# A change to a kernel

A Trainium2 kernel in Tile for eight cores. Each change is traced through the code before it is run; then its result is given, and at the end why.

## The inputs

From the reference program:

~~~python
kernel_name = 'mk_recurrent_d1_jaxref_r4_3ddf59'
~~~

The reference program's inputs, by name, type and shape, before any split over the cores:

~~~text
L0_attn_hidden_states: bfloat16 [4, 1024, 256]
L0_attn_attn_norm_w: bfloat16 [256]
L0_attn_Wq: bfloat16 [256, 1024]
L0_attn_Wk: bfloat16 [256, 1024]
L0_attn_Wv: bfloat16 [256, 1024]
L0_attn_Wo: bfloat16 [1024, 256]
L0_attn_attn_out_norm_w: bfloat16 [128]
L0_attn_mlp_norm_w: bfloat16 [256]
L0_attn_Wgate: bfloat16 [256, 1024]
L0_attn_Wup: bfloat16 [256, 1024]
L0_attn_Wdown: bfloat16 [1024, 256]
L0_ffn_w_gate: bfloat16 [704, 256]
L0_ffn_w_up: bfloat16 [704, 256]
L0_ffn_w_down: bfloat16 [256, 704]
~~~

## The kernel

This version passes the check below.

~~~python
from concourse import mybir, bass
from concourse.libnrt import PhysicalAddress, get_dma_mask_from_physical, logical_to_physical_core_id
from concourse.masks import make_identity
F32, BF, F16, I32, I16 = (mybir.dt.float32, mybir.dt.bfloat16, mybir.dt.float16,
                          mybir.dt.int32, mybir.dt.int16)
A = mybir.AluOpType
F = mybir.ActivationFunctionType
AX = mybir.AxisListType
P = 128
D = 256
H = 8
INTER = 1024
FI = 704
NC = 8
EPS = 1e-5
SHIFT = 1.0 - 2.0 ** -22
NWARM = 12
NB2, NS1 = 2, 4
WCOLS = 2 * 88 + 2 * 88 + 6 * 32
def input_shard_spec():
    all8 = ("core_a", "core_b", "hbm")
    return {
        "L0_attn_hidden_states": (("core_a", "core_b"), "hbm", None),
        "L0_ffn_w_gate": (all8, None),
        "L0_ffn_w_up": (all8, None),
        "L0_ffn_w_down": (all8, None),
    }
class Plan:
    LAT = {"PE": 0, "DVE": 130, "ACT": 100, "POOL": 130, "NET": 0}
    CROSS = 170
    def __init__(self, bufs):
        self.bufs = bufs
        self.units = {}
        self.users = {}
    def add(self, name, engines, fn, deps=(), take=None, use=(), bias=0):
        assert name not in self.units, name
        for d in deps:
            assert d in self.units, (name, d)
        self.units[name] = dict(engines=engines, fn=fn, deps=list(deps), take=take, bias=bias)
        for b in list(use) + ([take[1]] if take else []):
            self.users.setdefault(b, []).append(name)
    def order(self):
        U = self.units
        succ = {n: [] for n in U}
        for n, u in U.items():
            for d in u["deps"]:
                succ[d].append(n)
        tail = {}
        for n in reversed(list(U)):
            u = U[n]
            tail[n] = min(u["engines"].values()) + max([tail[s] + 150 for s in succ[n]], default=0) + u["bias"]
        fin, eng_of, start = {}, {}, {}
        free = {}
        taken = {t: [] for t in self.bufs}
        left = set(U)
        waiting = {n: len(u["deps"]) for n, u in U.items()}
        ready = [n for n in U if not waiting[n]]
        def earliest(n, e):
            t = free.get(e, 0)
            for d in U[n]["deps"]:
                lat = self.LAT[e] if eng_of[d] == e else (0 if eng_of[d] == "NET" else self.CROSS)
                t = max(t, fin[d] + lat)
            if U[n]["take"]:
                tag = U[n]["take"][0]
                k = len(taken[tag]) - self.bufs[tag]
                if k >= 0:
                    for w in self.users[taken[tag][k]]:
                        if w not in fin:
                            return None
                        t = max(t, fin[w] + (0 if eng_of[w] == e else self.CROSS))
            return t
        while left:
            best = None
            for n in ready:
                for e, d in U[n]["engines"].items():
                    t = earliest(n, e)
                    if t is None:
                        continue
                    alt = 0
                    if len(U[n]["engines"]) > 1:
                        alt = d - min(U[n]["engines"].values())
                    key = (t + 0.3 * alt, -tail[n])
                    if best is None or key < best[0]:
                        best = (key, n, e, t, d)
            assert best, ("stuck", sorted(ready), {t: v[-4:] for t, v in taken.items()})
            _, n, e, t, d = best
            start[n], fin[n], eng_of[n] = t, t + d, e
            if e == "NET":
                pass
            else:
                free[e] = t + d
            if U[n]["take"]:
                taken[U[n]["take"][0]].append(U[n]["take"][1])
            left.discard(n)
            ready.remove(n)
            for s in succ[n]:
                waiting[s] -= 1
                if not waiting[s]:
                    ready.append(s)
        self.start, self.fin, self.eng_of = start, fin, eng_of
        seq = sorted(U, key=lambda n: start[n])
        return seq
    def emit(self):
        for n in self.order():
            fn = self.units[n]["fn"]
            if fn is not None:
                fn(self.eng_of[n])
def kernel(tc, ins, outs):
    nc = tc.nc
    V, S, G, T = nc.vector, nc.scalar, nc.gpsimd, nc.tensor
    E = mybir.EngineType
    x = ins["L0_attn_hidden_states"][:].flatten_outer_dims()
    out = outs[0][:].flatten_outer_dims()
    groups = [list(range(NC))]
    with (
        tc.sbuf_pool(name="c", bufs=1) as c,
        tc.sbuf_pool(name="w2", bufs=2) as w2,
        tc.psum_pool(name="pb", bufs=NB2) as pb,
        tc.psum_pool(name="ps", bufs=NS1) as ps,
        tc.manual_schedule(engines={E.PE, E.Activation, E.DVE, E.Pool}),
    ):
        xo = c.tile([P, 4, D], BF, name="xo")
        wr = c.tile([P, 768], BF, name="wr")
        nw = c.tile([P, 5], BF, name="nw")
        nc.sync.dma_start(out=xo[:], in_=x.rearrange("(a p) d -> p a d", p=P))
        def load_w(name, k, n):
            t = c.tile([P, k, n], BF, name=name.replace("L0_attn_", ""))
            nc.sync.dma_start(out=t[:], in_=ins[name][:, :].rearrange("(k p) n -> p k n", p=P))
            return t
        G.memset(wr[:].bitcast(I32), 0)
        wd_in = ins["L0_ffn_w_down"]
        nc.scalar.dma_start(out=wr[0:88, 0:256], in_=ins["L0_ffn_w_gate"][:, :])
        nc.scalar.dma_start(out=wr[0:88, 256:512], in_=ins["L0_ffn_w_up"][:, :])
        for g in range(4):
            nc.sync.dma_start(out=wr[32 * g:32 * g + 32, 512:640], in_=wd_in[:, 128 * g:128 * g + 128])
        nc.sync.dma_start(out=wr[0:32, 640:768], in_=wd_in[:, 512:640])
        nc.sync.dma_start(out=wr[32:64, 640:704], in_=wd_in[:, 640:704])
        nc.scalar.dma_start(out=nw[:, 0:2], in_=ins["L0_attn_attn_norm_w"][:].rearrange("(k p) -> p k", p=P))
        wv = load_w("L0_attn_Wv", 2, 1024)
        wk = load_w("L0_attn_Wk", 2, 1024)
        wq = load_w("L0_attn_Wq", 2, 1024)
        nc.scalar.dma_start(out=nw[:, 2:4], in_=ins["L0_attn_mlp_norm_w"][:].rearrange("(k p) -> p k", p=P))
        nc.scalar.dma_start(out=nw[:, 4:5], in_=ins["L0_attn_attn_out_norm_w"][:].rearrange("(k p) -> p k", p=P))
        wo = load_w("L0_attn_Wo", 8, 256)
        wg = load_w("L0_attn_Wgate", 2, 1024)
        wu = load_w("L0_attn_Wup", 2, 1024)
        wdn = load_w("L0_attn_Wdown", 8, 256)
        every = c.tile([P, NC, WCOLS], F16, name="every")
        sall = c.tile([P, 1024], BF, name="sall")
        allo = c.tile([P, 4, NC, D], BF, name="allo")
        with tc.collective(replica_groups=groups, shared_outs=[every[:], sall[:], allo[:]], sems=6) as cc:
            ones = c.tile([P, 1], BF, name="ones")
            V.memset(ones[:], 1.0)
            warm = c.tile([P, 512], BF, name="warm")
            V.memset(warm[:].bitcast(I32), 0)
            sil = c.tile([P, 1], F32, name="sil")
            S.activation(sil[:], ones[:], F.Silu)
            idb = c.tile([P, P], BF, name="idb")
            make_identity(nc, idb[:])
            idh = c.tile([P, P], F16, name="idh")
            G.tensor_copy(idh[:], idb[:])
            tri = c.tile([P, P], BF, name="tri")
            G.memset(tri[:], 1.0)
            G.affine_select(out=tri[:], in_=tri[:], pattern=[[1, P]], compare_op=A.is_ge, fill=0.0,
                            base=0, channel_multiplier=-1)
            sel = c.tile([P, 2], F32, name="sel")
            V.memset(sel[:, 0:1], 0.0)
            V.memset(sel[:, 1:2], 1.0)
            pid_v = nc.vector.partition_id()
            half_v = pid_v % 2
            mask = c.tile([P, 1], F32, name="mask")
            V.tensor_copy(mask[:], sel[:, bass.ds(half_v, 1)])
            nwf = c.tile([P, 5], F32, name="nwf")
            pwm = ps.tile([P, 512], F32, name="s1")
            for i in range(NWARM):
                T.matmul(pwm[:], warm[:, 0:P], warm[:], start=True, stop=True)
            def ct(name, shape, dt):
                return c.tile([P] + shape, dt, name=name)
            hb, dx, hT = ct("hb", [4, D], BF), ct("dx", [4, D], F32), ct("hT", [2, 512], BF)
            st, mv = ct("st_ln", [4, 6], F32), ct("mv_ln", [4, 2], F32)
            ve, rc, nm = ct("ve_ln", [2, 4], F32), ct("rc_ln", [2, 4], F32), ct("nm", [4], F32)
            rstd = rc[:, 0, :]
            qT, kT, vt = ct("qT", [H, 512], BF), ct("kT", [H, 512], BF), ct("vt", [4, 1024], BF)
            wq4, xq, mine = ct("wq4", [768], F16), ct("xq", [4, D], F16), ct("mine", [WCOLS], F16)
            xqT = ct("xqT", [2, 512], F16)
            sts = [ct(f"st{a}", [1024], BF) for a in range(4)]
            attn = [ct(f"attn{a}", [H, P], BF) for a in range(4)]
            gact, x1, u = ct("gact", [4, D], F32), ct("x1", [4, D], F32), ct("u", [4, D], F32)
            ss2, r2 = ct("ss2", [4], F32), ct("r2", [4], F32)
            ssq, rr, rb = ct("ssq", [4, H], F32), ct("rr", [4, H], F32), ct("rb", [4, H], BF)
            h2b, h2T, act = hb, hT, kT
            mineo, sp = ct("mineo", [4, D], BF), ct("sp", [1024], BF)
            sc = [sp, sts[0], sts[1], sts[2]]
            B_ = {}
            plan = Plan({"b2": NB2, "s1": NS1, "kt": 2, "hj": 2, "sg": 2, "ht": 2, "hm": 2, "hq": 2, "hqT": 2,
                         "ham": 4, "sq": 2, "Rs": 2, "on": 2, "sm": 2, "sx": 2})
            U = plan.add
            def ts(a):
                return slice(a * P, (a + 1) * P)
            def pe(cols):
                return {"PE": cols * 0.5}
            def copy(e, dst, src, scale=None):
                if e == "ACT":
                    S.activation(dst, src, F.Copy, **({} if scale is None else {"scale": scale}))
                elif e == "DVE":
                    if scale is None:
                        V.tensor_copy(dst, src)
                    else:
                        V.tensor_scalar(dst, src, scale, None, A.mult)
                else:
                    G.tensor_copy(dst, src)
            def p2p(target, dst, src, sem):
                for arm in tc.SwitchCoreId([E.Pool], n=256):
                    r = arm.logical % 8
                    slot = arm.node_id_4 & 1
                    me, to = (logical_to_physical_core_id(arm.logical - r + i, slot, trn_type="TRN2") for i in (r, target(r)))
                    pa = PhysicalAddress.from_phys(to)
                    cc.remote_dma(dst(r), src, remote_sem=sem, pid=pa.pnc, routing_id=pa.rid,
                                  dma_engine_mask=get_dma_mask_from_physical(me, to))
            def tt(e, *args):
                (V if e == "DVE" else G).tensor_tensor(*args)
            def newton(tag, src, dst, n, dep, pool):
                y, t = pool.tile([P, n], F32, name=f"ny_{tag}"), pool.tile([P, n], F32, name=f"nt_{tag}")
                U(f"{tag}.0", {"DVE": 75}, lambda e: V.tensor_scalar(y[:].bitcast(I32), src.bitcast(I32), -0.5, float(0x5F3759DF), A.mult, A.add), dep)
                for i in range(2):
                    U(f"{tag}.{3 * i + 1}", {"DVE": 80}, lambda e: V.scalar_tensor_tensor(t[:], src, -0.5, y[:], A.mult, A.mult), [f"{tag}.{3 * i}"])
                    U(f"{tag}.{3 * i + 2}", {"DVE": 80}, lambda e: V.tensor_tensor(t[:], t[:], y[:], A.mult), [f"{tag}.{3 * i + 1}"])
                    U(f"{tag}.{3 * i + 3}", {"DVE": 80}, lambda e, i=i: V.scalar_tensor_tensor(dst if i == 1 else y[:], t[:], 1.5, y[:], A.add, A.mult), [f"{tag}.{3 * i + 2}"])
                return f"{tag}.6"
            for n, t in (("xo", 2900), ("wr", 5300), ("wv", 7400), ("wk", 9000), ("wq", 10600), ("wo", 13000), ("wg", 14500),
                         ("wu", 16000), ("wdn", 17500), ("nw", 4500)):
                U(n, {"NET": t}, None)
            for a in range(4):
                U(f"bs{a}", {"DVE": 335}, lambda e, a=a: V.bn_stats(st[:, a, :], xo[:, a, :]), ["xo"])
            for a in range(4):
                U(f"ba{a}", {"DVE": 75}, lambda e, a=a: V.bn_aggr(mv[:, a, :], st[:, a, :]), [f"bs{a}"])
            ba = [f"ba{a}" for a in range(4)]
            U("ve1", {"DVE": 71}, lambda e: V.tensor_scalar(ve[:, 1, :], mv[:, :, 1], 1.0 + EPS, EPS * EPS, A.mult, A.add), ba)
            U("ve0", {"DVE": 71}, lambda e: V.tensor_scalar(ve[:, 0, :], mv[:, :, 1], EPS, None, A.add), ba)
            U("nm", {"DVE": 71}, lambda e: V.tensor_scalar(nm[:], mv[:, :, 0], -1.0, None, A.mult), ba)
            for a in range(4):
                U(f"dx{a}", {"ACT": 450}, lambda e, a=a: S.activation(dx[:, a, :], xo[:, a, :], F.Identity, bias=nm[:, a:a + 1]), ["nm"])
            rcd = newton("ln", ve[:].rearrange("p a b -> p (a b)"), rc[:].rearrange("p a b -> p (a b)"), 8, ["ve0", "ve1"], c)
            U("nwf0", {"DVE": 70}, lambda e: V.tensor_copy(nwf[:], nw[:]), ["nw"])
            for a in range(4):
                U(f"hb{a}", {"DVE": 256}, lambda e, a=a: V.tensor_scalar(hb[:, a, :], xo[:, a, :], mv[:, a, 0:1], rc[:, 1, a:a + 1], A.subtract, A.mult), [rcd])
            for b in range(2):
                def f(e, b=b):
                    B_["pt", b] = pt = ps.tile([P, 2, 2, P], BF, name="s1")
                    for j in range(2):
                        for k in range(2):
                            T.transpose(pt[:, k, j, :], hb[:, 2 * b + j, k * P:(k + 1) * P], idb[:])
                U(f"hTt{b}", pe(512), f, [f"hb{2 * b}", f"hb{2 * b + 1}"], take=("s1", f"pt{b}"))
                for k in range(2):
                    U(f"hT{b}{k}", {"ACT": 310, "DVE": 260}, lambda e, b=b, k=k: copy(e, hT[:, k, b * 256:(b + 1) * 256], B_["pt", b][:, k].rearrange("p a t -> p (a t)"), nwf[:, k:k + 1]),
                      [f"hTt{b}", "nwf0"], use=[f"pt{b}"])
            hTd = [["hT00", "hT01"], ["hT10", "hT11"]]
            def quant(tag, nb, src, dst, rst, dep):
                am, iv = ct(f"am_{tag}", [nb], F32), ct(f"iv_{tag}", [nb], F32)
                t, m = ct(f"qt_{tag}", [nb, 16], F32), ct(f"qm_{tag}", [nb, 16], F32)
                n = nb * 16
                U(f"{tag}am", {"DVE": 70 + n * 1.04}, lambda e: V.tensor_reduce(am[:], src, AX.X, A.max, apply_absolute_value=True), dep)
                d = [f"{tag}am"]
                if rst is not None:
                    g = am[:].rearrange("p (a b) -> p a b", b=16), iv[:].rearrange("p (a b) -> p a b", b=16)
                    U(f"{tag}ar", {"DVE": 110}, lambda e: V.tensor_tensor(g[0], g[0], rst, A.mult), d + [rcd])
                    d = [f"{tag}ar"]
                U(f"{tag}as", {"DVE": 95}, lambda e: V.tensor_scalar(am[:], am[:], 1.0 / 6.0, 1e-12, A.mult, A.max), d)
                U(f"{tag}rc", {"DVE": 50 + 6.5 * nb}, lambda e: V.reciprocal(iv[:], am[:]), [f"{tag}as"])
                if rst is not None:
                    U(f"{tag}iv", {"DVE": 110}, lambda e: V.scalar_tensor_tensor(g[1], g[1], SHIFT, rst, A.mult, A.mult), [f"{tag}rc"])
                else:
                    U(f"{tag}iv", {"DVE": 95}, lambda e: V.tensor_scalar(iv[:], iv[:], SHIFT, None, A.mult), [f"{tag}rc"])
                two = {"DVE": 70 + 1.04 * n, "POOL": 60 + 2.2 * n}
                bc = lambda v: v[:].unsqueeze(2).to_broadcast([P, nb, 16])
                U(f"{tag}t", two, lambda e: tt(e, t[:], src, bc(iv), A.mult), [f"{tag}iv"])
                U(f"{tag}m1", {"DVE": 70 + 0.52 * n}, lambda e: V.tensor_scalar(m[:].bitcast(I32), t[:].bitcast(I32), 0x7F800000, None, A.bitwise_and), [f"{tag}t"])
                U(f"{tag}m2", {"DVE": 70 + 0.52 * n}, lambda e: V.tensor_scalar(m[:], m[:], 1.0, 1.5 * 2.0 ** 22, A.max, A.mult), [f"{tag}m1"])
                U(f"{tag}p", two, lambda e: tt(e, t[:], t[:], m[:], A.add), [f"{tag}m2"])
                U(f"{tag}s", two, lambda e: tt(e, t[:], t[:], m[:], A.subtract), [f"{tag}p"])
                U(f"{tag}q", two, lambda e: tt(e, dst, t[:], bc(am), A.mult), [f"{tag}s"])
                return f"{tag}q"
            wqd = []
            for i in range(2):
                s = slice(384 * i, 384 * i + 384)
                wqd.append(quant(f"w{i}", 24, wr[:, s].rearrange("p (b k) -> p b k", k=16), wq4[:, s].rearrange("p (b k) -> p b k", k=16), None, ["wr"]))
                def f(e, i=i):
                    B_["pw", i] = pw = ps.tile([P, 3, P], F16, name="s1")
                    for j in range(3):
                        T.transpose(pw[:, j, :], wq4[:, (3 * i + j) * P:(3 * i + j + 1) * P], idh[:])
                U(f"wT{i}", pe(384), f, [wqd[-1]], take=("s1", f"pw{i}"))
            U("mi0", {"DVE": 200, "ACT": 280}, lambda e: copy(e, mine[:, 0:264].rearrange("p (a r) -> p a r", a=3), B_["pw", 0][:, :, 0:88]), ["wT0"], use=["pw0"])
            U("mi1", {"DVE": 120, "ACT": 130}, lambda e: copy(e, mine[:, 264:352], B_["pw", 1][:, 0, 0:88]), ["wT1"], use=["pw1"])
            U("mi2", {"DVE": 165, "ACT": 220}, lambda e: copy(e, mine[:, 352:544], B_["pw", 1][:, 1:3, :].rearrange("p a r -> p (a r)")[:, 0:192]), ["wT1"], use=["pw1"])
            def f(e):
                inc = cc.remote_dma_broadcast_einops(every[:], mine[:], remote_sem=cc.sems[0], repeat="R p f -> S p R f")
                cc.wait_inc(cc.sems[0], inc, acquire=[every[:]])
            U("wsend", {"POOL": 60}, f, ["mi0", "mi1", "mi2"])
            U("every", {"NET": 5500}, None, ["wsend"])
            xqd = []
            for b in range(2):
                s = slice(2 * b, 2 * b + 2)
                xqd.append(quant(f"x{b}", 32, dx[:, s].rearrange("p a (b k) -> p (a b) k", k=16), xq[:, s].rearrange("p a (b k) -> p (a b) k", k=16),
                                 rstd[:, s].unsqueeze(2).to_broadcast([P, 2, 16]), [f"dx{2 * b}", f"dx{2 * b + 1}"]))
                def f(e, b=b):
                    B_["pt", 2 + b] = pt = ps.tile([P, 2, 2, P], F16, name="s1")
                    for j in range(2):
                        for k in range(2):
                            T.transpose(pt[:, k, j, :], xq[:, 2 * b + j, k * P:(k + 1) * P], idh[:])
                U(f"xTt{b}", pe(512), f, [xqd[b]], take=("s1", f"xpt{b}"))
                U(f"xT{b}", {"DVE": 331, "ACT": 480}, lambda e, b=b: copy(e, xqT[:, :, b * 256:(b + 1) * 256], B_["pt", 2 + b][:].rearrange("p k a t -> p k (a t)")), [f"xTt{b}"], use=[f"xpt{b}"])
            EV = {"ACT": 904, "DVE": 1140}
            def projT(nm_, dst, w, wd):
                for g in range(4):
                    def f(e, g=g):
                        B_[nm_, g] = pq = pb.tile([P, 1024], F32, name="b2")
                        for j in range(2):
                            h = 2 * g + j
                            for k in range(2):
                                T.matmul(pq[:, j * 512:(j + 1) * 512], w[:, k, h * P:(h + 1) * P], hT[:, k, :], start=(k == 0), stop=(k == 1))
                    U(f"{nm_}m{g}", pe(2048), f, hTd[0] + hTd[1] + [wd], take=("b2", f"{nm_}p{g}"))
                    U(f"{nm_}{g}", EV, lambda e, g=g: copy(e, dst[:, 2 * g:2 * g + 2, :].rearrange("p a t -> p (a t)"), B_[nm_, g][:]), [f"{nm_}m{g}"], use=[f"{nm_}p{g}"])
            for a in range(4):
                def f(e, a=a):
                    B_["v", a] = pv = pb.tile([P, 1024], F32, name="b2")
                    for n in range(2):
                        for k in range(2):
                            T.matmul(pv[:, n * 512:(n + 1) * 512], hT[:, k, ts(a)], wv[:, k, n * 512:(n + 1) * 512], start=(k == 0), stop=(k == 1))
                U(f"vm{a}", pe(2048), f, hTd[a // 2] + ["wv"], take=("b2", f"vp{a}"))
                U(f"v{a}", EV, lambda e, a=a: copy(e, vt[:, a, :], B_["v", a][:]), [f"vm{a}"], use=[f"vp{a}"])
            projT("k", kT, wk, "wk")
            kd = [f"k{g}" for g in range(4)]
            for a in range(4):
                def f(e, a=a):
                    B_["pk", a] = pk = ps.tile([P, H, P], BF, name="s1")
                    for h in range(H):
                        T.transpose(pk[:, h, :], kT[:, h, ts(a)], idb[:])
                U(f"kt{a}", pe(1024), f, kd, take=("s1", f"pk{a}"))
                def f(e, a=a):
                    B_["kt", a] = w2.tile([P, H, P], BF, name="kt")
                    copy(e, B_["kt", a][:], B_["pk", a][:])
                U(f"kc{a}", {"DVE": 600, "ACT": 904}, f, [f"kt{a}"], take=("kt", f"kts{a}"), use=[f"pk{a}"])
            for a in range(4):
                for g in range(2):
                    def f(e, a=a, g=g):
                        if a == 0:
                            B_["pS", g] = ps.tile([P, 512], F32, name="s1")
                        for h in range(4 * g, 4 * g + 4):
                            T.matmul(B_["pS", g][:, (h % 4) * P:(h % 4 + 1) * P], B_["kt", a][:, h, :], vt[:, a, h * P:(h + 1) * P],
                                     start=(a == 0 and h % 4 == 0), stop=True, skip_group_check=True)
                    U(f"S{a}{g}m", pe(512), f, [f"kc{a}", f"v{a}"] + ([f"S{a - 1}{g}"] if a else []), take=("s1", f"pS{g}") if a == 0 else None,
                      use=[f"kts{a}"] + ([f"pS{g}"] if a else []))
                    U(f"S{a}{g}", {"ACT": 480, "DVE": 600}, lambda e, a=a, g=g: copy(e, sts[a][:, g * 512:(g + 1) * 512], B_["pS", g][:]), [f"S{a}{g}m"], use=[f"pS{g}"])
            def f(e):
                p2p(lambda r: r ^ 1, lambda r: sall[:], sts[3][:], cc.sems[1])
                cc.wait_inc(cc.sems[1], 16, acquire=[sall[:]])
            U("ssend", {"POOL": 60}, f, ["S30", "S31"], bias=5000)
            U("sall", {"NET": 4000}, None, ["ssend"])
            U("sp", {"DVE": 400}, lambda e: V.tensor_scalar(sp[:], sall[:], mask[:], None, A.mult), ["sall"])
            scd = ["sp"]
            for a in range(3):
                U(f"sc{a}", {"DVE": 602}, lambda e, a=a: V.tensor_tensor(sts[a][:], sts[a][:], sp[:], A.add), ["sp", f"S{a}0", f"S{a}1"])
                scd.append(f"sc{a}")
            projT("q", qT, wq, "wq")
            for a in range(4):
                for b in range(2):
                    def f(e, a=a, b=b):
                        B_["pat", a, b] = pat = ps.tile([P, 4, P], F32, name="s1")
                        for j in range(4):
                            h = 4 * b + j
                            T.matmul(pat[:, j, :], kT[:, h, ts(a)], qT[:, h, ts(a)], start=True, stop=True)
                    U(f"am{a}{b}", pe(512), f, [f"k{2 * b}", f"k{2 * b + 1}", f"q{2 * b}", f"q{2 * b + 1}"], take=("s1", f"pat{a}{b}"))
                    U(f"at{a}{b}", {"DVE": 602}, lambda e, a=a, b=b: V.tensor_tensor(attn[a][:, 4 * b:4 * b + 4, :], B_["pat", a, b][:], tri[:].unsqueeze(1).to_broadcast([P, 4, P]), A.mult),
                      [f"am{a}{b}"], use=[f"pat{a}{b}"])
            def w2t(key, a, shape, dt, name):
                B_[key, a] = w2.tile([P] + shape, dt, name=name)
                return B_[key, a]
            for a in range(4):
                for n in range(2):
                    def f(e, a=a, n=n):
                        B_["pf", a, n] = pf = pb.tile([P, 2, 512], F32, name="b2")
                        for m in range(2):
                            for k in range(2):
                                o = (2 * m + k) * 88
                                T.matmul(pf[:, m, 0:352], xqT[:, k, ts(a)], every[:, 4 * n:4 * n + 4, o:o + 88], start=(k == 0), stop=(k == 1))
                    U(f"f{a}{n}m", pe(1408), f, [f"xT{a // 2}", "every"] + ([f"f{a}0m"] if n else [f"f{a - 1}1m"] if a else []) + ([f"f{a - 2}t"] if a > 1 and not n else []), take=("b2", f"pf{a}{n}"))
                    def f(e, a=a, n=n):
                        B_["sg", a, n] = sg = w2.tile([P, 352], F32, name="sg")
                        S.activation(sg[:], B_["pf", a, n][:, 0, 0:352], F.Silu)
                    U(f"f{a}{n}s", {"ACT": 344}, f, [f"f{a}{n}m"], take=("sg", f"sg{a}{n}"), use=[f"pf{a}{n}"])
                    def f(e, a=a, n=n):
                        if n == 0:
                            w2t("hj", a, [16, 44], F32, "hj")
                        V.tensor_tensor(B_["hj", a][:, :, 22 * n:22 * n + 22].rearrange("p j b -> p b j"),
                                        B_["sg", a, n][:].rearrange("p (b j) -> p b j", j=16),
                                        B_["pf", a, n][:, 1, 0:352].rearrange("p (b j) -> p b j", j=16), A.mult)
                    U(f"f{a}{n}j", {"DVE": 435}, f, [f"f{a}{n}s"] + ([f"f{a}0j"] if n else []), take=("hj", f"hj{a}") if n == 0 else None,
                      use=[f"pf{a}{n}", f"sg{a}{n}"] + ([f"hj{a}"] if n else []))
                def f(e, a=a):
                    w2t("ham", a, [44], F32, "ham")
                    V.tensor_reduce(B_["ham", a][:], B_["hj", a][:].rearrange("p j b -> p b j"), AX.X, A.max, apply_absolute_value=True)
                U(f"f{a}am", {"DVE": 802}, f, [f"f{a}0j", f"f{a}1j"], take=("ham", f"ham{a}"), use=[f"hj{a}"])
                U(f"f{a}as", {"DVE": 92}, lambda e, a=a: V.tensor_scalar(B_["ham", a][:], B_["ham", a][:], 1.0 / 6.0, 1e-12, A.mult, A.max), [f"f{a}am"])
                def f(e, a=a):
                    w2t("hiv", a, [44], F32, "hiv")
                    V.reciprocal(B_["hiv", a][:], B_["ham", a][:])
                U(f"f{a}rc", {"DVE": 344}, f, [f"f{a}as"], use=[f"ham{a}"])
                def f(e, a=a):
                    t = w2t("ht", a, [16, 44], F16, "ht")
                    tt(e, t[:], B_["hj", a][:], B_["hiv", a][:].unsqueeze(1).to_broadcast([P, 16, 44]), A.mult)
                HQ = {"DVE": 800, "POOL": 1630}
                U(f"f{a}t", HQ, f, [f"f{a}rc"], take=("ht", f"ht{a}"), use=[f"hj{a}", f"ham{a}"])
                def f(e, a=a):
                    m = w2t("hm", a, [16, 44], F16, "hm")
                    V.tensor_scalar(m[:].bitcast(I16), B_["ht", a][:].bitcast(I16), 0x7C00, None, A.bitwise_and)
                U(f"f{a}m1", {"DVE": 252}, f, [f"f{a}t"], take=("hm", f"hm{a}"), use=[f"ht{a}"])
                U(f"f{a}m2", {"DVE": 252}, lambda e, a=a: V.tensor_scalar(B_["hm", a][:], B_["hm", a][:], 1.0, 1.5 * 2.0 ** 9, A.max, A.mult), [f"f{a}m1"], use=[f"hm{a}"])
                U(f"f{a}p", {"DVE": 435}, lambda e, a=a: V.tensor_tensor(B_["ht", a][:], B_["ht", a][:], B_["hm", a][:], A.add), [f"f{a}m2"], use=[f"hm{a}", f"ht{a}"])
                U(f"f{a}u", {"DVE": 435}, lambda e, a=a: V.tensor_tensor(B_["ht", a][:], B_["ht", a][:], B_["hm", a][:], A.subtract), [f"f{a}p"], use=[f"hm{a}", f"ht{a}"])
                def f(e, a=a):
                    hq = w2t("hq", a, [768], BF, "hq")
                    (V if e == "DVE" else G).memset(hq[:, 704:768], 0.0)
                    tt(e, hq[:, 0:704].rearrange("p (b j) -> p b j", j=16), B_["ht", a][:].rearrange("p j b -> p b j"),
                       B_["ham", a][:].unsqueeze(2).to_broadcast([P, 44, 16]), A.mult)
                U(f"f{a}q", {"DVE": 880, "POOL": 1720}, f, [f"f{a}u"], take=("hq", f"hq{a}"), use=[f"ht{a}", f"ham{a}"])
                def f(e, a=a):
                    B_["ph", a] = pt = ps.tile([P, 6, P], BF, name="s1")
                    for i in range(6):
                        T.transpose(pt[:, i, :], B_["hq", a][:, i * P:(i + 1) * P], idb[:])
                U(f"f{a}T", pe(768), f, [f"f{a}q"], take=("s1", f"ph{a}"), use=[f"hq{a}"])
                def f(e, a=a):
                    copy(e, w2t("hqT", a, [6, P], BF, "hqT")[:], B_["ph", a][:])
                U(f"f{a}c", {"DVE": 465, "ACT": 690}, f, [f"f{a}T"], take=("hqT", f"hqT{a}"), use=[f"ph{a}"])
                def f(e, a=a):
                    B_["pg", a] = pf = ps.tile([P, D], F32, name="s1")
                    for i in range(6):
                        T.matmul(pf[:], B_["hqT", a][:, i, :], every[:, :, 352 + 32 * i:384 + 32 * i], start=(i == 0), stop=(i == 5))
                U(f"f{a}d", pe(1536), f, [f"f{a}c"], take=("s1", f"pg{a}"), use=[f"hqT{a}"])
                U(f"f{a}g", {"ACT": 264}, lambda e, a=a: S.activation(gact[:, a, :], B_["pg", a][:], F.Silu), [f"f{a}d"], use=[f"pg{a}"])
            for a in range(4):
                def f(e, a=a):
                    B_["po", a] = po = pb.tile([P, H, P], F32, name="b2")
                    for h in range(H):
                        T.matmul(po[:, h, :], vt[:, a, h * P:(h + 1) * P], attn[a][:, h, :], start=True, stop=False)
                        T.matmul(po[:, h, :], sc[a][:, h * P:(h + 1) * P], qT[:, h, ts(a)], start=False, stop=True)
                U(f"o{a}m", pe(2048), f, [f"at{a}0", f"at{a}1", scd[a], f"v{a}"] + [f"q{g}" for g in range(4)], take=("b2", f"po{a}"))
                U(f"o{a}b", EV, lambda e, a=a: copy(e, attn[a][:].rearrange("p h t -> p (h t)"), B_["po", a][:].rearrange("p h t -> p (h t)")), [f"o{a}m"], use=[f"po{a}"])
                def f(e, a=a):
                    sq = w2t("sq", a, [H, P], BF, "sq")
                    if e == "ACT":
                        S.activation(sq[:], B_["po", a][:], F.Square)
                    else:
                        tt(e, sq[:], attn[a][:], attn[a][:], A.mult)
                U(f"o{a}s", {"ACT": 904, "DVE": 602}, f, [f"o{a}b"], take=("sq", f"sq{a}"), use=[f"po{a}"])
                def f(e, a=a):
                    B_["pq", a] = pq1 = ps.tile([P, H], F32, name="s1")
                    for h in range(H):
                        T.matmul(pq1[:, h:h + 1], B_["sq", a][:, h, :], ones[:], start=True, stop=True)
                U(f"o{a}z", {"PE": 200}, f, [f"o{a}s"], take=("s1", f"pq{a}"), use=[f"sq{a}"])
                U(f"o{a}y", {"DVE": 73}, lambda e, a=a: V.tensor_scalar(ssq[:, a, :], B_["pq", a][:], 1.0 / P, EPS, A.mult, A.add), [f"o{a}z"], use=[f"pq{a}"])
            for b in range(2):
                sl = slice(2 * b, 2 * b + 2)
                ond = newton(f"on{b}", ssq[:, sl, :].rearrange("p a h -> p (a h)"), rr[:, sl, :].rearrange("p a h -> p (a h)"), 2 * H, [f"o{2 * b}y", f"o{2 * b + 1}y"], c)
                U(f"rb{b}", {"DVE": 77}, lambda e, sl=sl: V.tensor_copy(rb[:, sl, :], rr[:, sl, :]), [ond])
                for a in (2 * b, 2 * b + 1):
                    def f(e, a=a):
                        B_["pR", a] = pR = pb.tile([P, H, P], F32, name="b2")
                        for h in range(H):
                            T.matmul(pR[:, h, :], rb[:, a, h:h + 1].to_broadcast([P, P]), idb[:], start=True, stop=True)
                    U(f"R{a}m", pe(1024), f, [f"rb{b}"], take=("b2", f"pR{a}"))
                    def f(e, a=a):
                        copy(e, w2t("Rs", a, [H, P], BF, "Rs")[:], B_["pR", a][:], nwf[:, 4:5])
                    U(f"R{a}", {"ACT": 998, "DVE": 1200}, f, [f"R{a}m"], take=("Rs", f"Rs{a}"), use=[f"pR{a}"])
                    def f(e, a=a):
                        V.tensor_tensor(w2t("on", a, [H, P], BF, "on")[:], attn[a][:], B_["Rs", a][:], A.mult)
                    U(f"n{a}", {"DVE": 602}, f, [f"R{a}", f"o{a}b", f"o{a}s"], take=("on", f"on{a}"), use=[f"Rs{a}"])
                    def f(e, a=a):
                        B_["pwo", a] = pw_ = ps.tile([P, D], F32, name="s1")
                        for h in range(H):
                            T.matmul(pw_[:], B_["on", a][:, h, :], wo[:, h, :], start=(h == 0), stop=(h == H - 1))
                    U(f"W{a}", pe(2048), f, [f"n{a}", "wo"], take=("s1", f"pwo{a}"), use=[f"on{a}"])
                    U(f"x1{a}", {"DVE": 396}, lambda e, a=a: V.scalar_tensor_tensor(x1[:, a, :], dx[:, a, :], rstd[:, a:a + 1], B_["pwo", a][:], A.mult, A.add), [f"W{a}"], use=[f"pwo{a}"])
                    def f(e, a=a):
                        S.activation(w2t("sqx", a, [D], F32, "sqx")[:], x1[:, a, :], F.Square, accum_out=ss2[:, a:a + 1])
                    U(f"ss{a}", {"ACT": 400}, f, [f"x1{a}"])
                ms2 = ct(f"ms2{b}", [2], F32)
                U(f"ms{b}", {"DVE": 70}, lambda e, sl=sl, ms2=ms2: V.tensor_scalar(ms2[:], ss2[:, sl], 1.0 / D, EPS, A.mult, A.add), [f"ss{2 * b}", f"ss{2 * b + 1}"])
                r2d = newton(f"r2{b}", ms2[:], r2[:, sl], 2, [f"ms{b}"], c)
                for a in (2 * b, 2 * b + 1):
                    U(f"hb2{a}", {"ACT": 400, "DVE": 260}, lambda e, a=a: copy(e, h2b[:, a, :], x1[:, a, :], r2[:, a:a + 1]), [r2d])
                def f(e, b=b):
                    B_["pt", 4 + b] = pt = ps.tile([P, 2, 2, P], BF, name="s1")
                    for j in range(2):
                        for k in range(2):
                            T.transpose(pt[:, k, j, :], h2b[:, 2 * b + j, k * P:(k + 1) * P], idb[:])
                U(f"h2t{b}", pe(512), f, [f"hb2{2 * b}", f"hb2{2 * b + 1}"], take=("s1", f"h2p{b}"))
                for k in range(2):
                    U(f"h2T{b}{k}", {"DVE": 260, "ACT": 360}, lambda e, b=b, k=k: copy(e, h2T[:, k, b * 256:(b + 1) * 256], B_["pt", 4 + b][:, k].rearrange("p a t -> p (a t)"), nwf[:, 2 + k:3 + k]),
                      [f"h2t{b}"], use=[f"h2p{b}"])
            for b in range(2):
                tb = slice(b * 256, (b + 1) * 256)
                for g in range(4):
                    def f(e, b=b, g=g, tb=tb):
                        B_["pm", b, g] = pm = pb.tile([P, 2, 2, 256], F32, name="b2")
                        for j, w in enumerate((wg, wu)):
                            for i in range(2):
                                for k in range(2):
                                    T.matmul(pm[:, j, i, :], w[:, k, (2 * g + i) * P:(2 * g + i + 1) * P], h2T[:, k, tb], start=(k == 0), stop=(k == 1))
                    U(f"M{b}{g}m", pe(2048), f, [f"h2T{b}0", f"h2T{b}1", "wg", "wu"], take=("b2", f"pm{b}{g}"))
                    def f(e, b=b, g=g):
                        B_["sm", b, g] = sm = w2.tile([P, 2, 256], BF, name="sm")
                        S.activation(sm[:], B_["pm", b, g][:, 0], F.Silu)
                    U(f"M{b}{g}s", {"ACT": 478}, f, [f"M{b}{g}m"], take=("sm", f"sm{b}{g}"), use=[f"pm{b}{g}"])
                    U(f"M{b}{g}", {"DVE": 602}, lambda e, b=b, g=g, tb=tb: V.tensor_tensor(act[:, 2 * g:2 * g + 2, tb], B_["sm", b, g][:], B_["pm", b, g][:, 1], A.mult),
                      [f"M{b}{g}s"] + [f"am{a}{g // 2}" for a in (2 * b, 2 * b + 1)], use=[f"sm{b}{g}", f"pm{b}{g}"])
            for a in range(4):
                U(f"u{a}", {"POOL": 690, "DVE": 335}, lambda e, a=a: tt(e, u[:, a, :], x1[:, a, :], gact[:, a, :], A.mult), [f"x1{a}", f"f{a}g"])
                U(f"uu{a}", {"POOL": 630, "DVE": 335}, lambda e, a=a: tt(e, u[:, a, :], u[:, a, :], xo[:, a, :], A.add), [f"u{a}"])
                def f(e, a=a):
                    B_["pd", a] = pd = ps.tile([P, D], F32, name="s1")
                    for i in range(8):
                        T.matmul(pd[:], act[:, i, ts(a)], wdn[:, i, :], start=(i == 0), stop=(i == 7))
                U(f"D{a}", pe(2048), f, [f"M{a // 2}{g}" for g in range(4)] + ["wdn"], take=("s1", f"pd{a}"))
                def f(e, a=a):
                    V.tensor_tensor(w2t("sx", a, [D], F32, "sx")[:], gact[:, a, :], B_["pd", a][:], A.mult)
                U(f"y{a}", {"DVE": 335}, f, [f"D{a}", f"f{a}g"], take=("sx", f"sx{a}"), use=[f"pd{a}"])
                U(f"z{a}", {"DVE": 335}, lambda e, a=a: V.tensor_tensor(mineo[:, a, :], B_["sx", a][:], u[:, a, :], A.add), [f"y{a}", f"uu{a}"], use=[f"sx{a}"])
                def f(e, a=a):
                    inc = cc.remote_dma_broadcast_einops(allo[:, a], mineo[:, a, :], remote_sem=cc.sems[2 + a], repeat="R p f -> S p R f")
                    cc.wait_inc(cc.sems[2 + a], inc, acquire=[allo[:, a]])
                    for r in range(2):
                        nc.sync.dma_start(out=out.rearrange("(r a p) d -> a p r d", p=P, a=4)[a, :, 4 * r:4 * r + 4, :],
                                          in_=allo[:, a, 4 * r:4 * r + 4, :])
                U(f"send{a}", {"POOL": 60}, f, [f"z{a}"])
                U(f"out{a}", {"NET": 8000}, None, [f"send{a}"])
            plan.emit()
~~~

## The check

Each version is built for the chip and then run in the instruction-level simulator with its race detector on. The run must end, and the outputs must be finite and agree with the reference within bounds. A version can fail by a data race, a semaphore race, a deadlock, NaN or inf, wrong values, a read of memory that it has not written, or a refusal by the build. The simulator fills memory that was never written with NaN and refuses most reads of bytes that still belong to an earlier tile. Tile gives a tile its slot at its first write; tiles of one tag take their slots in the order in which the code first writes them, while other ready work may be reordered; a deadlock over slots is found when the kernel is built.

## Change 1, to the kernel above

~~~diff
--- before.py
+++ after.py
@@ -209,14 +209,17 @@
                         V.tensor_scalar(dst, src, scale, None, A.mult)
                 else:
                     G.tensor_copy(dst, src)
-            def p2p(target, dst, src, sem):
+            def p2p(target, dst, src, sem, acquire):
                 for arm in tc.SwitchCoreId([E.Pool], n=256):
                     r = arm.logical % 8
-                    slot = arm.node_id_4 & 1
-                    me, to = (logical_to_physical_core_id(arm.logical - r + i, slot, trn_type="TRN2") for i in (r, target(r)))
-                    pa = PhysicalAddress.from_phys(to)
-                    cc.remote_dma(dst(r), src, remote_sem=sem, pid=pa.pnc, routing_id=pa.rid,
-                                  dma_engine_mask=get_dma_mask_from_physical(me, to))
+                    phys = [logical_to_physical_core_id(arm.logical - r + i, arm.node_id_4 & 1, trn_type="TRN2") for i in range(NC)]
+                    def mask_to(i, j):
+                        return get_dma_mask_from_physical(phys[i], phys[j])
+                    pa = PhysicalAddress.from_phys(phys[target(r)])
+                    cc.remote_dma(dst(r), src, remote_sem=sem, pid=pa.pnc, routing_id=pa.rid, dma_engine_mask=mask_to(r, target(r)))
+                    inc = sum(mask_to(i, r).bit_count() for i in range(NC) if target(i) == r)
+                    if inc:
+                        cc.wait_inc(sem, inc, acquire=[acquire])
             def tt(e, *args):
                 (V if e == "DVE" else G).tensor_tensor(*args)
             def newton(tag, src, dst, n, dep, pool):
@@ -352,8 +355,7 @@
                       use=[f"kts{a}"] + ([f"pS{g}"] if a else []))
                     U(f"S{a}{g}", {"ACT": 480, "DVE": 600}, lambda e, a=a, g=g: copy(e, sts[a][:, g * 512:(g + 1) * 512], B_["pS", g][:]), [f"S{a}{g}m"], use=[f"pS{g}"])
             def f(e):
-                p2p(lambda r: r ^ 1, lambda r: sall[:], sts[3][:], cc.sems[1])
-                cc.wait_inc(cc.sems[1], 16, acquire=[sall[:]])
+                p2p(lambda r: r ^ 1, lambda r: sall[:], sts[3][:], cc.sems[1], sall[:])
             U("ssend", {"POOL": 60}, f, ["S30", "S31"], bias=5000)
             U("sall", {"NET": 4000}, None, ["ssend"])
             U("sp", {"DVE": 400}, lambda e: V.tensor_scalar(sp[:], sall[:], mask[:], None, A.mult), ["sall"])
@@ -526,8 +528,7 @@
                 U(f"y{a}", {"DVE": 335}, f, [f"D{a}", f"f{a}g"], take=("sx", f"sx{a}"), use=[f"pd{a}"])
                 U(f"z{a}", {"DVE": 335}, lambda e, a=a: V.tensor_tensor(mineo[:, a, :], B_["sx", a][:], u[:, a, :], A.add), [f"y{a}", f"uu{a}"], use=[f"sx{a}"])
                 def f(e, a=a):
-                    inc = cc.remote_dma_broadcast_einops(allo[:, a], mineo[:, a, :], remote_sem=cc.sems[2 + a], repeat="R p f -> S p R f")
-                    cc.wait_inc(cc.sems[2 + a], inc, acquire=[allo[:, a]])
+                    p2p(lambda r: 0, lambda r: allo[:, a, r, :], mineo[:, a, :], cc.sems[2 + a], allo[:, a])
                     for r in range(2):
                         nc.sync.dma_start(out=out.rearrange("(r a p) d -> a p r d", p=P, a=4)[a, :, 4 * r:4 * r + 4, :],
                                           in_=allo[:, a, 4 * r:4 * r + 4, :])
~~~

### Trace

1. The hunks, in order.
 - `p2p` gains an `acquire` argument. Each arm now builds `phys`, the eight physical ids of its group, and a helper `mask_to(i, j)`. It sends with `mask_to(r, target(r))`, sums `mask_to(i, r).bit_count()` over the senders whose target is r, and waits inside the arm only under `if inc:`.
 - `ssend` drops its own `cc.wait_inc(cc.sems[1], 16, ...)` and passes `sall[:]` as `acquire`. It touches `sems[1]`, `sall` and `sts[3]`.
 - `send{a}` replaces the broadcast into `allo[:, a]` by `p2p(lambda r: 0, lambda r: allo[:, a, r, :], mineo[:, a, :], cc.sems[2 + a], allo[:, a])`, and its separate wait goes. The two output DMAs stay. It touches `sems[2..5]`, `allo` and `mineo`. No tile, tag or PSUM bank changes.

2. New names and scopes. `NC` is 8, so `phys` has eight entries and `target(r)` is in 0..7 for both callers. `mask_to` closes over the `phys` of the current arm and is called within that arm. In `send{a}` the destination lambda reads `a` from `f(e, a=a)`, which is bound, and `p2p` calls it at once. Nothing is left undefined.

3. Shapes. The destination `allo[:, a, r, :]` is [128, 256] BF from `allo` [P, 4, 8, 256]. The source `mineo[:, a, :]` is [128, 256] BF. Elements and dtype match, and both are SBUF. For `ssend`, `sall[:]` and `sts[3][:]` are both [128, 1024] BF, as before.

4. Is `ssend` still complete? With `target = r ^ 1`, for r = 0 the only i with `i ^ 1 == 0` is 1; for r = 3 it is 2; for r = 7 it is 6. Each core has one sender, so `inc` is the bit count of that sender's mask. The removed constant was 16. The body of `get_dma_mask_from_physical` is left out, so whether this count is 16 is not visible. The old line accepted 16 as the full completion of one such transfer; the Trainium skill says in its DMA page that only the full count means that all data landed. If the mask names all 16 engines, the two agree. No fault follows from the printed lines.

5. Can the moved `ssend` wait form a cycle? Each arm issues its send before its wait, on Pool. Cores 0 and 1 both send `sts[3]` and then wait for each other's data, and neither send depends on the other core's wait. The order send, then wait, closes this one. `sall` is still acquired before the `sp` read, because every core's arm has a nonzero sum.

6. Does `send{a}` at core 0 gather everything? `target` is constantly 0. In arm 0 all of i = 0..7 qualify, so `inc` is the sum of eight bit counts, one per sender, on `sems[2 + a]`. For a = 0 the eight writes go to `allo[:, 0, 0..7, :]`, disjoint slices of 256 elements; for a = 3 they go to `allo[:, 3, 0..7, :]` on `sems[5]`. No bytes overlap and no semaphore is shared between different a. Waiting for the whole sum admits no early pass when each sender adds its mask's count. Core 0's view of `allo[:, a]` is then complete.

7. What do cores 1..7 receive? For r = 1, `target(i) == 1` holds for no i, because target is always 0. The sum is empty, `inc` is 0, and `if inc:` skips the wait. The same holds for a middle core, r = 4, and for the last, r = 7. No remote transfer names these cores: `pa` is always made from `phys[0]`, so the address `allo[:, a, r, :]` is resolved in core 0's SBUF. A send from core 4 writes core 0's slice 4, not its own.

8. Is there another writer of `allo` on cores 1..7? `allo = c.tile([P, 4, NC, D], BF, name="allo")` is never memset or copied into. Its old writer was `remote_dma_broadcast_einops(allo[:, a], ...)` with `R p f -> S p R f`, which filled all R slots on every receiver S. That call is removed. `shared_outs` declares the tile and puts no data in it. Pool `c` has bufs=1 and distinct names, so these bytes are not a recycled slot of an earlier tile.

9. Is the read on those cores skipped? The two lines after `p2p` stand outside every arm: `for r in range(2): nc.sync.dma_start(out=..., in_=allo[:, a, 4 * r:4 * r + 4, :])`. Every core executes them. On core 1 with a = 0, r = 0 the DMA reads `allo[:, 0, 0:4, :]`, which is 128 x 4 x 256 elements that nothing wrote; r = 1 reads slots 4..7 likewise; a = 3 repeats this. Even the core's own result is absent, since `mineo` left for core 0 only.

10. What is in those bytes? Never-written memory is filled with NaN, so the DMA moves NaN into `out` on cores 1..7. Each core's `out` covers all 8 x 512 rows, so all 4096 rows on seven cores are not finite. If the comparison looked at core 0 alone, its output would be right by step 6, but the NaN still passes through the other cores' DMAs. Which cores' outputs are compared is not printed.

11. Remaining places. A transfer from core 0 to itself uses `mask_to(0, 0)`; the removed broadcast also included the own slot, and the mask's value is not printed. Pool on cores 1..7 does not block in `send{a}`, and core 0 waits only for sends that need nothing back from its own waits: no cycle. Space and tags are unchanged.

12. Weighing. The self-mask and the bit counts are open but rest on unseen code. The certain fault, on every schedule, is that seven cores have no writer of `allo` and still store it to `out`. The effect should show as NaN, in the store or in the output; reporting it as an unwritten read is the near alternative. A pass would need the other seven cores' outputs to be ignored altogether. The forecast is failure by NaN.

Verdict before the run: it produces NaN or inf (chance of passing: 9 in 100).

### Result

The version read memory that it had not written, or went out of bounds.

~~~text
concourse.bass_interp.WorkerFailure: Worker process crashed during simulation: 2 (exit code 1), 3 (exit code 1), 4 (exit code 1), 5 (exit code 1), 6 (exit code 1), 7 (exit code 1), 8 (exit code 1)
Worker 2 raised RuntimeError: Attempt to read data for sbuf tensor allo_140 (id: 18) accessed memory that's uninitialized
(The other workers' errors are in this exception's `raised`, and on stderr.)
~~~

## Trying a fix

Steps 7 to 9 found this fault: `target` is constantly 0, so workers 2 to 8, likely cores 1 to 7, read `allo_140` unwritten in the output DMA. Each core must deliver its slice to all eight, with one wait over all senders; gating the stores would leave seven `out` incomplete.

~~~diff
--- before.py
+++ after.py
@@ -216,7 +216,8 @@
                     def mask_to(i, j):
                         return get_dma_mask_from_physical(phys[i], phys[j])
-                    pa = PhysicalAddress.from_phys(phys[target(r)])
-                    cc.remote_dma(dst(r), src, remote_sem=sem, pid=pa.pnc, routing_id=pa.rid, dma_engine_mask=mask_to(r, target(r)))
-                    inc = sum(mask_to(i, r).bit_count() for i in range(NC) if target(i) == r)
+                    for to in target(r):
+                        pa = PhysicalAddress.from_phys(phys[to])
+                        cc.remote_dma(dst(r), src, remote_sem=sem, pid=pa.pnc, routing_id=pa.rid, dma_engine_mask=mask_to(r, to))
+                    inc = sum(mask_to(i, r).bit_count() for i in range(NC) if r in target(i))
                     if inc:
                         cc.wait_inc(sem, inc, acquire=[acquire])
@@ -356,5 +357,5 @@
                     U(f"S{a}{g}", {"ACT": 480, "DVE": 600}, lambda e, a=a, g=g: copy(e, sts[a][:, g * 512:(g + 1) * 512], B_["pS", g][:]), [f"S{a}{g}m"], use=[f"pS{g}"])
             def f(e):
-                p2p(lambda r: r ^ 1, lambda r: sall[:], sts[3][:], cc.sems[1], sall[:])
+                p2p(lambda r: [r ^ 1], lambda r: sall[:], sts[3][:], cc.sems[1], sall[:])
             U("ssend", {"POOL": 60}, f, ["S30", "S31"], bias=5000)
             U("sall", {"NET": 4000}, None, ["ssend"])
@@ -529,5 +530,5 @@
                 U(f"z{a}", {"DVE": 335}, lambda e, a=a: V.tensor_tensor(mineo[:, a, :], B_["sx", a][:], u[:, a, :], A.add), [f"y{a}", f"uu{a}"], use=[f"sx{a}"])
                 def f(e, a=a):
-                    p2p(lambda r: 0, lambda r: allo[:, a, r, :], mineo[:, a, :], cc.sems[2 + a], allo[:, a])
+                    p2p(lambda r: range(NC), lambda r: allo[:, a, r, :], mineo[:, a, :], cc.sems[2 + a], allo[:, a])
                     for r in range(2):
                         nc.sync.dma_start(out=out.rearrange("(r a p) d -> a p r d", p=P, a=4)[a, :, 4 * r:4 * r + 4, :],
~~~

Every core now receives eight disjoint slices of `allo[:, a]`, and one wait counts all eight senders, so both output reads find written bytes. The new risks are the unseen masks, including the one for a core's own slot, whose bit counts must equal the increments, and eight sends in each arm, which enlarge the Pool program. The data path is complete, so these risks leave a pass more likely than not. Chance of passing: 66 in 100.

The patched version passed the check.

The run confirms that eight writers per core, with one wait over all senders, close the fault in the simulator; the patched version was not run on a chip. The patch cures the fault but gives up the gather onto core 0 alone, and each core now sends eight times per chunk. "Each core must deliver its slice to all eight" rests on all eight outputs being wanted, and which are compared is not printed.

## Why change 1 failed

The rule that decides the case comes from the check: a DMA's read of an SBUF tile that the version has not written is refused. No wait protects cores 1 to 7, because their arms announce nothing. A read after the join waits for the largest total over the arms, and the join pads the smaller ones up to it, so those DMAs go ahead. Before the change the broadcast filled all eight slots on every receiver.

On a chip (not run) nothing printed refuses such a read: core 0's gather is complete, and the other seven would store leftover bytes.

The trace in hindsight. The forecast was right about the cause, not the form: steps 7 to 9 decided it.

Step 10, "the DMA moves NaN into `out`", is false: the read was refused first. Its "all 4096 rows on seven cores are not finite" and "the NaN still passes through the other cores' DMAs" fall with it. Step 12, "The effect should show as NaN, in the store or in the output", is false too: it showed as a refused read. Its condition for a pass, that the other seven cores' outputs be ignored, is not enough: the read alone fails this version.

Step 1, "waits inside the arm", step 5, "then wait for each other's data", and step 11, "core 0 waits only for sends", are false as waits on Pool: by default `cc.wait_inc` executes nothing and later users of the `acquire` buffer wait.

The mask counts of steps 4 and 11 rested on left-out lines; the patched version keeps `mask_to`, the own slot included, and its pass shows that the announced counts hold in the simulator, though it prints none of their values.

To carry over. When a broadcast becomes a send to a single core, check every read of the receive buffer that still runs on all cores, and find who writes those bytes on the cores that are no longer a target.
